# A change to a kernel

A Trainium2 kernel in raw Bass. Each change is traced through the code before it is run; then its result is given, and at the end why.

## The reference

~~~python
import numpy as np
import jax
import jax.numpy as jnp
def _softmax(x, axis=-1):
    return jax.nn.softmax(x, axis=axis)
def _gelu(x):
    return jax.nn.gelu(x, approximate=True)
def _silu(x):
    return jax.nn.silu(x)
def _sigmoid(x):
    return jax.nn.sigmoid(x)
def _layernorm(x, axis=-1, eps=1e-5):
    m = jnp.mean(x, axis=axis, keepdims=True)
    v = jnp.var(x, axis=axis, keepdims=True)
    return (x - m) / jnp.sqrt(v + eps)
def _scatter_add(tgt, idx, src, axis=0):
    return tgt.at[idx].add(src)
def _segment_sum(src, seg, n):
    return jax.ops.segment_sum(src, seg, n)
kernel_name = 'mk_adj_resnorm_d1_adj_64_16c427'
def setup_inputs(seed: int = 0):
    np.random.seed(seed)
    _w = jnp.asarray
    def _rec_inputs():
        import jax
        import jax.numpy as jnp
        _gk = jax.random.key(seed)
        x = -9.806e-05 + 1 * jax.random.normal(jax.random.fold_in(_gk, 1), (8192, 64), jnp.float32)
        _a = jax.random.bernoulli(jax.random.fold_in(_gk, 2), 0.00195312, (8192, 8192))
        _a = jnp.logical_or(_a, jnp.swapaxes(_a, -1, -2))
        _a = jnp.logical_or(_a, jnp.eye(8192, dtype=bool))
        _af = _a.astype(jnp.float32)
        adj = _af
        return x, adj
    x, adj = _rec_inputs()
    def _L0_gnn_setup():
        import jax, jax.numpy as jnp
        import numpy as np
        N, D_IN, D_OUT = (8192, 64, 64)
        MAX_NEIGH = 100
        DECAY = 0.5
        key = jax.random.key(seed)
        k1, k2, k3, k4 = jax.random.split(key, 4)
        stdv = 1.0 / np.sqrt(D_OUT)
        inputs = {'input': jax.random.normal(k1, (N, D_IN), dtype=jnp.float32), 'adj': jax.random.randint(k2, (N, N), 0, 2).astype(jnp.float32), 'weight': jax.random.uniform(k3, (D_IN, D_OUT), minval=-stdv, maxval=stdv, dtype=jnp.float32), 'bias': jax.random.uniform(k4, (D_OUT,), minval=-stdv, maxval=stdv, dtype=jnp.float32)}
        return inputs
    _L0_gnn_all = _L0_gnn_setup()
    _L0_gnn_in = {k: v for k, v in _L0_gnn_all.items() if k in ('weight', 'bias', )}
    del _L0_gnn_all
    return {
        "x": x,
        "adj": adj,
        "L0_gnn_weight": _L0_gnn_in["weight"],
        "L0_gnn_bias": _L0_gnn_in["bias"],
    }
def reference(x, adj, L0_gnn_weight, L0_gnn_bias):
    import jax
    import jax.numpy as jnp
    def _L0_gnn_ref(input, adj, weight, bias):
        import jax, jax.numpy as jnp
        import numpy as np
        N, D_IN, D_OUT = (8192, 64, 64)
        MAX_NEIGH = 100
        DECAY = 0.5
        support = input @ weight
        mask = (adj != 0).astype(support.dtype)
        rank = jnp.cumsum(mask, axis=1)
        deg = rank[:, -1:]
        k = jnp.minimum(deg, float(MAX_NEIGH))
        pos = rank - (deg - k)
        w = mask * jnp.where(pos > 0, DECAY ** (k - pos), 0.0)
        out = w @ support + bias
        return out
    x = _layernorm(x + _L0_gnn_ref(x, adj, L0_gnn_weight, L0_gnn_bias), axis=-1)
    return x
_drawn_inputs = setup_inputs
def setup_inputs(seed=0):
    import zlib
    import numpy as np
    out = dict(_drawn_inputs(seed))
    spreads = {}
    factors = {}
    for name, (base, spread) in spreads.items():
        noise = np.random.default_rng([zlib.crc32(name.encode()), seed]).standard_normal(out[name].shape)
        drawn = base * np.exp(spread * noise) if base else spread * noise
        out[name] = jnp.asarray(drawn.astype(out[name].dtype))
    for name, factor in factors.items():
        out[name] = (out[name] * factor).astype(out[name].dtype)
    return out
~~~

## The kernel

This version passes the check below. Parts that the changes do not touch are left out, as marked.

~~~python
def bass_decayed_graph_layernorm(nc, x_columns, adj_blocks, weight, bias, out):
    from contextlib import ExitStack
    from concourse import mybir
    fp32, bf16, fp16 = mybir.dt.float32, mybir.dt.bfloat16, mybir.dt.float16
    u16, i32 = mybir.dt.uint16, mybir.dt.int32
    ALU = mybir.AluOpType
    ACT = mybir.ActivationFunctionType
    AX = mybir.AxisListType
    P = 128
    D, N = x_columns.shape
    GROUPS, BLOCKS, ROWS = adj_blocks.shape[1], adj_blocks.shape[3], adj_blocks.shape[4]
    CHAINS = 2
    CS = range(CHAINS)
    SLABS = N // (ROWS * CHAINS)
    PAIRS = N // P // 2
    STEPS = SLABS * PAIRS
    BANK = 512
    HALVES = ROWS // BANK
    TILES = ROWS // P
    HI, LO, OVER = 0, 1, 2
    UNITS = 4
    MASKS = 7
# ... lines 23 to 30 stand in the diff
    MAX_NEIGH = 100
    OWN = 128
    START = 255
    SPENT = START - MAX_NEIGH
    ABSENT = OWN + SPENT
    ONE = (134 << 7) - 128
    SMALL = 127 - MAX_NEIGH
    TOP = 14
    BIAS, MANTISSA = 127, 23
    EPS = 1e-5
    HALF = N // 2
# ... lines 42 to 49 stand in the diff
        def sb(name, shape, dt):
            return ctx.enter_context(nc.sbuf_tensor(name, shape, dt))
        def pb(name, shape, dt):
            return ctx.enter_context(nc.psum_tensor(name, shape, dt))
        def sem(name):
# ... lines 55 to 75 stand in the diff
        sup_left = sb("sup_left", [P, CHAINS, PARTS, D], fp16)
        left_unscaled = sb("left_unscaled", [P, D], fp32)
        count_hi = sb("count_hi", [P, P], bf16)
# ... lines 79 to 85 stand in the diff
        halves = [sb(f"halves{c}", [P, TILES, 6], fp32) for c in CS]
        moments = [sb(f"moments{c}", [P, TILES, 2], fp32) for c in CS]
# ... lines 88 to 113 stand in the diff
        x_left_made = sem("x_left_made")
        sup_summed = sem("sup_summed")
        left_summed = sem("left_summed")
        step_kept = sem("step_kept")
        left_kept = sem("left_kept")
        scale_steps = sem("scale_steps")
        largest_found = sem("largest_found")
        turned_made = sem("turned_made")
        scales_spread = sem("scales_spread")
        scales_made = sem("scales_made")
# ... lines 124 to 135 stand in the diff
        left_weighed = sem("left_weighed")
        summed = [sem(f"summed{c}") for c in CS]
        sums_copied = [sem(f"sums_copied{c}") for c in CS]
        turns_made = [sem(f"turns_made{c}") for c in CS]
        norm_steps = [sem(f"norm_steps{c}") for c in CS]
        inverted = [sem(f"inverted{c}") for c in CS]
        stored = [sem(f"stored{c}") for c in CS]
        stored_last = [sem(f"stored_last{c}") for c in CS]
        def number(b, i):
            return 2 * i + (b == HI)
        rounds = []
        for i in range(STEPS):
            rounds += [(LO, i), (HI, i)]
            if i > 0 and i % PAIRS == 0:
                rounds.append((OVER, i // PAIRS - 1))
        rounds.append((OVER, SLABS - 1))
        def chains_of(b, i):
            return (1, 0) if b == LO and i > 1 and i % PAIRS == 1 else (0, 1)
        units = [(c, i, TWO) for i in range(0, STEPS - TWO, TWO) for c in CS]
        units += [(c, i, 1) for i in range(STEPS - TWO, STEPS) for c in CS]
        unit_of = {(c, i + k): (u, k) for u, (c, i, pairs) in enumerate(units) for k in range(pairs)}
        masks_made = [(i + k, c) for c, i, pairs in units for k in range(pairs)]
# ... lines 158 to 168 stand in the diff
        def _(sp):
            def load(u):
                c, i, pairs = units[u]
                if u >= UNITS:
                    c_before, i_before, pairs_before = units[u - UNITS]
                    sp.wait_ge(mask_ready[c_before], i_before + pairs_before)
                g, k = divmod(i, TWO)
# ... lines 176 to 198 stand in the diff
                  .then_inc(stored_last[c], 16)
            for c in CS:
                sp.wait_ge(stored[c], (SLABS - 1) * 16)
                sp.wait_ge(stored_last[c], 16)
        @block.gpsimd
        def _(pool):
            def step(made):
                made.then_inc(const_steps, 1)
            step(pool.memset(count_hi[:, :], 0.0))
            step(pool.memset(count_lo[:, :], 0.0))
# ... lines 209 to 234 stand in the diff
                               base=-D, pattern=[[-1, D]], channel_multiplier=1).then_inc(consts_made, 1)
            pool.memset(ones_f[:, :], 1.0).then_inc(consts_made, 1)
# ... lines 237 to 280 stand in the diff
                    .then_inc(inverted[c], 1)
            def store(slab, c):
# ... lines 283 to 301 stand in the diff
                    if slab > 0 and n == NORM_LAST[c]:
                        store(slab - 1, c)
            for c in CS:
# ... lines 305 to 315 stand in the diff
            act.wait_ge(left_summed, 1)
# ... lines 317 to 323 stand in the diff
                act.activation(wts_left[:, :].bitcast(u16), count[0][:, :], ACT.Relu,
                               bias=shift[:, 1:2], scale=float(OWN)).then_inc(left_weighed, 1)
# ... lines 326 to 335 stand in the diff
            for b, i in rounds:
                if b == OVER:
                    weigh_left(i)
                    continue
                for c in chains_of(b, i):
                    weigh(b, i, c)
                if i == 0 and b == HI:
                    act.wait_ge(scales_made, 1)
# ... lines 344 to 352 stand in the diff
            for c in CS:
                copy_sums(SLABS - 1, c)
        @block.vector
        def _(dve):
            def compare(i, c):
                j, (u, k) = i % MASKS, unit_of[c, i]
# ... lines 359 to 373 stand in the diff
                if i % PAIRS == 0:
                    dve.wait_ge(consts_made, CONSTS)
                    dve.tensor_scalar(of, of, start[WINDOW, 0:1], None, ALU.subtract).then_inc(carried[c], 1)
# ... lines 377 to 414 stand in the diff
            def take_scales():
                dve.wait_ge(scales_spread, 1)
# ... lines 417 to 442 stand in the diff
                for t in range(TILES):
                    now = dve.bn_stats(halves[c][:, t, :], y[c][:, t, :])
                now.then_inc(norm_steps[c], 1)
                dve.wait_ge(norm_steps[c], slab * NORM + STATS)
                for t in range(TILES):
                    now = dve.bn_aggr(moments[c][:, t, :], halves[c][:, t, :])
                now.then_inc(norm_steps[c], 1)
                dve.wait_ge(norm_steps[c], slab * NORM + MOMENTS)
                dve.tensor_scalar(var[c][:, :], moments[c][:, :, 1], EPS, None, ALU.add)\
                   .then_inc(norm_steps[c], 1)
            def norm_last(slab, c):
                dve.wait_ge(norm_steps[c], slab * NORM + VAR)
                dve.tensor_tensor(y[c][:, :, :], y[c][:, :, :],
                                  moments[c][:, :, 0:1].broadcast_to([P, TILES, D]), ALU.subtract)\
                   .then_inc(norm_steps[c], 1)
                dve.wait_ge(norm_steps[c], slab * NORM + CENTRED)
                dve.wait_ge(inverted[c], slab + 1)
# ... lines 460 to 486 stand in the diff
                lower_left(c)
            for i in range(STEPS):
                slab, n = divmod(i, PAIRS)
                wanted = compared_by(min(i + 1, STEPS - 1))
                for c in CS:
                    if i > 1:
# ... lines 493 to 507 stand in the diff
                        norm_first(slab - 1, c)
# ... lines 509 to 517 stand in the diff
                norm_first(SLABS - 1, c)
            for c in CS:
                norm_last(SLABS - 1, c)
        @block.tensor
        def _(pe):
            mm = nc.tensor.matmul
            def halves_of(t):
                return [t[:, h * BANK:(h + 1) * BANK] for h in range(HALVES)]
            def count_pair(b, i, c):
                m = mask[i % MASKS]
                counts = halves_of(count[c])
                if number(b, i) > 0:
                    pe.wait_ge(wts_ready[c], number(b, i))
                if b == LO:
                    if c == 0 and i > 1 and i % PAIRS == 1:
                        pe.wait_ge(left_weighed, i // PAIRS)
                    pe.wait_ge(mask_ready[c], i + 1)
                    for h in range(HALVES):
                        mm(counts[h], count_lo[:, :], m[:, LO, c, h * BANK:(h + 1) * BANK],
                           start=True, stop=False)
                    pe.wait_ge(carried[c], i + 1)
                for h in range(HALVES):
                    now = mm(counts[h], (count_all if b == LO else count_hi)[:, :],
                             m[:, HI, c, h * BANK:(h + 1) * BANK], start=b == HI, stop=True)
# ... lines 542 to 569 stand in the diff
                for h, sums_of in enumerate(halves_of(acc[c])):
# ... lines 571 to 582 stand in the diff
                if b == LO:
                    if n == 0:
                        return [(HI, i - 1)] if i > 0 else []
                    return [] if n == 1 else [(LO, i - 2), (HI, i - 2)] if n == 2 else [(HI, i - 1)]
# ... lines 587 to 607 stand in the diff
                    count_left_over(i)
                    continue
                for c in chains_of(b, i):
                    count_pair(b, i, c)
                    for of in added_after(b, i):
                        add_up(*of, c)
                if (b, i) == (LO, 0):
# ... lines 615 to 631 stand in the diff
    import concourse.bacc as bacc
    import numpy as np
    from concourse import mybir
    from concourse.bass_utils import run_bass_kernel_spmd
    P, GROUP, ROWS = 128, 4, 1024
    x, adj = np.asarray(inputs["x"]), np.asarray(inputs["adj"])
    n = x.shape[0]
    adj_blocks = adj.T.reshape(n // (P * GROUP), GROUP, P, n // ROWS, ROWS)[::-1, ::-1].transpose(3, 0, 2, 1, 4)
    laid_out = {
        "x_columns": x.T,
        "adj_blocks": adj_blocks,
        "weight": np.asarray(inputs["L0_gnn_weight"]),
        "bias": np.asarray(inputs["L0_gnn_bias"]),
# ... lines 645 to 651 left out
    out_shape = (n // ROWS, P, ROWS // P, x.shape[1])
# ... lines 653 to 656 left out
~~~

## The check

Each version is built for the chip and then run in the instruction-level simulator with its race detector on. The run must end, and the outputs must be finite and agree with the reference within bounds. A version can fail by a data race, a semaphore race, a deadlock, NaN or inf, wrong values, a read of memory that it has not written, or a refusal by the build. The simulator fills memory that was never written with NaN and refuses most reads of bytes that still belong to an earlier tile.

## Change 1, to the kernel above

~~~diff
--- before.py
+++ after.py
@@ -23,8 +23,7 @@
     AHEAD = [4, 3, 2, 1]
     TWO = 2
     WINDOW = slice(96, 128)
-    X_LOAD, X_MASK = 20, 28
-    WTS = 6
+    WTS = 3
     TAKE, NORM_FIRST, NORM_LAST = 2, (4, 6), (6, 8)
     PARTS = 2
     assert PARTS * D == P
@@ -42,8 +41,9 @@
     PREP = BANK // D
     PREPS = N // P // PREP
     KEPT = 5
-    CONSTS = 11
-    LEFT = 2 * PAIRS
+    CONSTS = 14
+    LEFT = 2 * PAIRS * CHAINS
+    assert LEFT == P
     ADDED, TURNED, STATS, MOMENTS, VAR, CENTRED, SCALED = range(1, 8)
     NORM = SCALED
     with ExitStack() as ctx:
@@ -55,21 +55,23 @@
             return ctx.enter_context(nc.semaphore(name))
         adj_ring = [sb(f"adj_ring{r}", [P, BLOCKS, ROWS], fp32) for r in range(UNITS)]
         mask = [sb(f"mask{i}", [P, 2, CHAINS, ROWS], bf16) for i in range(MASKS)]
-        left = sb("left", [P, ROWS], bf16)
-        rows = [sb(f"rows{i}", [P, ROWS], bf16) for i in range(2)]
-        wts = [[sb(f"wts{c}_{i}", [P, ROWS], bf16) for i in range(WTS)] for c in CS]
+        mask_rows = [sb(f"mask_rows{i}", [P, ROWS], bf16) for i in range(2)]
+        left_before = [sb(f"left_before{i}", [P, ROWS], bf16) for i in range(2)]
+        wts = [sb(f"wts{i}", [P, 2, CHAINS, ROWS], bf16) for i in range(WTS)]
         wts_left = sb("wts_left", [P, ROWS], bf16)
         x_cols = sb("x_cols", [P, HALF], fp32)
-        x_left = sb("x_left", [P, CHAINS, LEFT], fp32)
-        w_sb = sb("w_sb", [P, D], fp32)
-        largest = sb("largest", [P, PREPS + 1], fp32)
+        x_left = sb("x_left", [P, 2, PAIRS, 2, CHAINS], fp32)
+        w_both = sb("w_both", [P, 2, D], fp32)
+        largest = sb("largest", [P, PREPS], fp32)
         largest_row = sb("largest_row", [P, 1], fp32)
         exponent = sb("exponent", [1, 4], fp32)
-        scales = sb("scales", [P, 3], fp32)
+        scales = sb("scales", [P, 2 + CHAINS], fp32)
         ident = sb("ident", [P, P], fp32)
         both_parts = sb("both_parts", [P, D], fp32)
+        of_half = sb("of_half", [P, CHAINS, D], fp32)
         ones_f = sb("ones_f", [1, P], fp32)
         but_last = sb("but_last", [1, P], fp32)
+        of_chain = sb("of_chain", [1, CHAINS, P], fp32)
         shift = sb("shift", [P, 2], fp32)
         start = sb("start", [P, 1], fp32)
         support = sb("support", [P, PAIRS, 2, PARTS, D], fp16)
@@ -79,7 +81,8 @@
         count_lo = sb("count_lo", [P, P], bf16)
         count_all = sb("count_all", [P, P], bf16)
         count_left = sb("count_left", [P, P], bf16)
-        count_rows = sb("count_rows", [P, P], bf16)
+        count_before = sb("count_before", [P, P], bf16)
+        count_last = [sb(f"count_last{c}", [P, P], bf16) for c in CS]
         bias_sb = sb("bias_sb", [P, 1], fp32)
         sums = [sb(f"sums{c}", [P, ROWS], fp32) for c in CS]
         y = [sb(f"y{c}", [P, TILES, D], fp32) for c in CS]
@@ -88,26 +91,28 @@
         var = [sb(f"var{c}", [P, TILES], fp32) for c in CS]
         inv = [sb(f"inv{c}", [P, TILES], fp32) for c in CS]
         minus_half = sb("minus_half", [P, TILES], fp32)
-        left_adj = sums[1]
         count = [pb(f"count{c}", [P, ROWS], fp32) for c in CS]
         acc = [pb(f"acc{c}", [P, ROWS], fp32) for c in CS]
         prep_bank = [t[:, h * BANK:(h + 1) * BANK] for t in count + acc for h in range(HALVES)]
         kept = [t[:, h * BANK:(h + 1) * BANK] for t in sums for h in range(HALVES)]
         kept.append(y[0][:, :, :].rearrange("p t d -> p (t d)"))
-        left_bank, turned, spread_scales = acc[0][:, 0:D], acc[0][0:1, P:2 * P], acc[0][:, 2 * P:2 * P + 3]
-        prep_steps = [(quarter, b) for first in (0, 1) for b in (LO, HI) for quarter in (first, first + 2)]
+        left_bank, turned = acc[0][:, 0:D], acc[0][0:1, P:2 * P]
+        spread_scales = acc[0][:, 2 * P:2 * P + 2 + CHAINS]
+        prep_steps = [(b, n) for n in range(0, PAIRS // 2, 4) for b in (LO, HI)]
         def of_step(s, part):
-            quarter, b = prep_steps[s]
-            return support[:, quarter * PREP:(quarter + 1) * PREP, b, part, :]
+            b, n = prep_steps[s]
+            return support[:, :, b, part, :].rearrange("p (q n) d -> p q n d", q=2)[:, :, n:n + 4, :]
         def unscaled(s):
-            return (kept[s] if s < KEPT else prep_bank[s]).rearrange("p (t d) -> p t d", d=D)
-        all_scale, up_scale, down_scale = scales[:, 0:1], scales[:, 2:3], scales[:, 1:2]
-        def left_rows(c):
-            return slice(c * LEFT, (c + 1) * LEFT)
+            return (kept[s] if s < KEPT else prep_bank[s]).rearrange("p (n q d) -> p q n d", q=2, d=D)
+        down_scale, up_scale = scales[:, 0:1], scales[:, 1:2]
+        def turned_to(slab, c):
+            return acc[c][:, 0:BANK] if slab < SLABS - 1 else count[1][:, c * BANK:(c + 1) * BANK]
+        def left_scale(c):
+            return scales[:, 2 + c:3 + c]
         const_steps = sem("const_steps")
         consts_made = sem("consts_made")
         tables_made = sem("tables_made")
-        rows_cleared = sem("rows_cleared")
+        w_cleared = sem("w_cleared")
         w_loaded = sem("w_loaded")
         cols_loaded = sem("cols_loaded")
         bias_loaded = sem("bias_loaded")
@@ -124,12 +129,10 @@
         sup_upper = sem("sup_upper")
         sup_lower = sem("sup_lower")
         adj_loaded = [sem(f"adj_loaded{r}") for r in range(UNITS)]
-        left_loaded = sem("left_loaded")
         mask_ready = [sem(f"mask_ready{c}") for c in CS]
-        left_ready = sem("left_ready")
         carried = [sem(f"carried{c}") for c in CS]
-        last_kept = sem("last_kept")
-        row_saved = [sem(f"row_saved{i}") for i in range(MASKS)]
+        mask_rows_saved = [sem(f"mask_rows_saved{i}") for i in range(MASKS)]
+        left_before_saved = [sem(f"left_before_saved{i}") for i in range(WTS)]
         counted = [sem(f"counted{c}") for c in CS]
         wts_ready = [sem(f"wts_ready{c}") for c in CS]
         left_counted = sem("left_counted")
@@ -158,11 +161,8 @@
         def compared_by(i):
             j = min(STEPS, i + AHEAD[min(i // PAIRS, SLABS - 1)]) - 1
             return max(masks_made.index((j, c)) for c in CS) + 1
-        def x_of(slab, c):
-            part, column = divmod((c * SLABS + slab) * ROWS, HALF)
-            return slice(part * D, (part + 1) * D), column
-        def bias_rows(c):
-            return slice((1 - c) * D, (2 - c) * D)
+        def uses(k, i, ring, saved=False):
+            return len([j for j in range(k, i, ring) if not (saved and j % PAIRS == PAIRS - 1)])
         of_groups = adj_blocks.rearrange("s g p b r -> (s g) p b r")
         block = ctx.enter_context(nc.Block())
         @block.sync
@@ -176,23 +176,9 @@
                 sp.dma_start(adj_ring[u % UNITS][:, 0:2 * pairs, :],
                              of_groups[c * SLABS * GROUPS + g, :, 2 * k:2 * (k + pairs), :])\
                   .then_inc(adj_loaded[u % UNITS], 16)
-            def load_left(slab):
-                if slab > 0:
-                    sp.wait_ge(turns_made[1], slab)
-                else:
-                    sp.wait_ge(sup_lower, PREPS)
-                for c in CS:
-                    for k in range(2):
-                        for b, p in ((HI, P - 1), (LO, 0)):
-                            sp.dma_start(left_adj[4 * c + 2 * k + b::8, :],
-                                         adj_blocks[c * SLABS + slab, :, p, 2 * k + b, :])\
-                              .then_inc(left_loaded, 16)
-            sp.dma_start(x_cols[:, :], x_columns.rearrange("d (h n) -> h d n", n=HALF))\
-              .then_inc(cols_loaded, 16)
+            sp.dma_start(x_cols[:, :], x_columns.rearrange("d (h n) -> (d h) n", h=2)).then_inc(cols_loaded, 16)
             for u in range(len(units)):
                 load(u)
-                if u % PAIRS == X_LOAD:
-                    load_left(u // PAIRS)
             for c in CS:
                 sp.wait_ge(norm_steps[c], SLABS * NORM)
                 sp.dma_start(out[c * SLABS + SLABS - 1, :, :, :], y[c][:, :, :])\
@@ -209,26 +195,30 @@
             step(pool.memset(count_all[:, :], -1.0))
             step(pool.memset(ident[:, :], 0.0))
             step(pool.memset(both_parts[:, :], 0.0))
+            step(pool.memset(of_half[:, :, :], 0.0))
             step(pool.memset(but_last[:, :], 1.0))
+            step(pool.memset(of_chain[:, :, :], 0.0))
             step(pool.memset(shift[:, :], -float(OWN * ABSENT)))
             step(pool.memset(start[:, :], 0.0))
-            step(pool.memset(x_left[:, :, :], 0.0))
-            pool.wait_ge(const_steps, 9)
-            for t, later in ((count_hi, 0), (count_lo, 1)):
+            step(pool.memset(x_left[:, :, :, :, :], 0.0))
+            pool.wait_ge(const_steps, 11)
+            for t in (count_hi, count_lo):
                 step(pool.affine_select(out=t[:, :], in_=t[:, :], compare_op=ALU.is_ge, fill=-1.0,
-                                        base=later, pattern=[[1, P]], channel_multiplier=-1))
+                                        base=0, pattern=[[1, P]], channel_multiplier=-1))
             step(pool.affine_select(out=both_parts[:, :], in_=both_parts[:, :], compare_op=ALU.not_equal, fill=1.0,
                                     base=0, pattern=[[-1, D]], channel_multiplier=1))
-            pool.wait_ge(const_steps, 12)
-            for t, later in ((count_hi, 0), (count_lo, 1)):
+            pool.wait_ge(const_steps, 14)
+            for t in (count_hi, count_lo):
                 step(pool.affine_select(out=t[:, :], in_=t[:, :], compare_op=ALU.not_equal,
-                                        fill=float(OWN), base=-later, pattern=[[-1, P]],
-                                        channel_multiplier=1))
-            pool.wait_ge(const_steps, 14)
-            pool.memset(count_hi[:, P - 1:P], 0.0).then_inc(consts_made, 1)
-            pool.memset(count_lo[:, P - 1:P], -1.0 / OWN).then_inc(consts_made, 1)
-            pool.memset(count_all[:, P - 1:P], -1.0 / OWN).then_inc(consts_made, 1)
+                                        fill=float(OWN), base=0, pattern=[[-1, P]], channel_multiplier=1))
+            pool.wait_ge(const_steps, 16)
+            for t in (count_hi, count_lo, count_all):
+                pool.memset(t[:, P - 1:P], -1.0 / OWN).then_inc(consts_made, 1)
             pool.memset(but_last[0:1, P - 1:P], 0.0).then_inc(consts_made, 1)
+            for c in CS:
+                pool.memset(of_chain[0:1, c, c::CHAINS], 1.0).then_inc(consts_made, 1)
+                pool.affine_select(out=of_half[:, c, :], in_=of_half[:, c, :], compare_op=ALU.not_equal, fill=1.0,
+                                   base=-c, pattern=[[-2, D]], channel_multiplier=1).then_inc(consts_made, 1)
             pool.affine_select(out=ident[:, :], in_=ident[:, :], compare_op=ALU.not_equal, fill=1.0,
                                base=0, pattern=[[-1, P]], channel_multiplier=1).then_inc(consts_made, 1)
             pool.affine_select(out=both_parts[:, :], in_=both_parts[:, :], compare_op=ALU.not_equal, fill=1.0,
@@ -237,44 +227,34 @@
             pool.memset(minus_half[:, :], -0.5).then_inc(consts_made, 1)
             pool.affine_select(out=shift[:, 0:1], in_=shift[:, 0:1], compare_op=ALU.not_equal, fill=float(ONE),
                                base=1 - P, pattern=[[0, 1]], channel_multiplier=1).then_inc(consts_made, 1)
+            for c in CS:
+                step(pool.affine_select(out=shift[:, 1:2], in_=shift[:, 1:2], compare_op=ALU.not_equal,
+                                        fill=float(OWN * ((OWN + 1) * START - ABSENT)),
+                                        base=-(4 * (PAIRS - 1) + c), pattern=[[0, 1]], channel_multiplier=1))
+                pool.wait_ge(const_steps, 17 + c)
             pool.affine_select(out=start[:, :], in_=start[:, :], compare_op=ALU.not_equal, fill=float(START),
                                base=1 - P, pattern=[[0, 1]], channel_multiplier=1).then_inc(consts_made, 1)
-            pool.memset(sup_left[:, :, :, :], 0.0).then_inc(consts_made, 1)
-            for t in rows:
-                pool.memset(t[:, :], 0.0).then_inc(rows_cleared, 1)
             pool.wait_ge(consts_made, CONSTS)
             pool.wait_ge(cols_loaded, 16)
-            for c in CS:
-                for h in range(2):
-                    if c + h > 0:
-                        pool.wait_ge(x_left_made, 2 * c + h)
-                    pool.tensor_copy(x_left[h * D:(h + 1) * D, c, h * PAIRS:(h + 1) * PAIRS]
-                                     .rearrange("d (k a) -> d k a", a=2),
-                                     x_cols[h * D:(h + 1) * D, :]
-                                     .rearrange("d (k a) -> d k a", a=2 * P)[:, :, ::2 * P - 1])\
-                        .then_inc(x_left_made, 1)
-            pool.wait_ge(x_left_made, 4)
-            step(pool.memset(count_left[:, :], 0.0))
-            step(pool.memset(count_rows[:, :], 0.0))
-            steps = 16
-            pool.wait_ge(const_steps, steps)
+            for h in range(2):
+                for b in (HI, LO):
+                    column = (1 - b) * P + P - 1
+                    pool.tensor_copy(x_left[:, h, h * PAIRS // 2:(h + 1) * PAIRS // 2, b, :],
+                                     x_cols[:, column::2 * P].rearrange("p (k c) -> p k c", c=1)
+                                     .broadcast_to([P, PAIRS // 2, CHAINS])).then_inc(x_left_made, 1)
+            for t in [count_left, count_before] + count_last:
+                step(pool.memset(t[:, :], 0.0))
+            pool.wait_ge(const_steps, 22)
             def fill(at, value, base, pattern):
-                step(pool.affine_select(out=at, in_=at, compare_op=ALU.not_equal, fill=value,
-                                        base=base, pattern=pattern, channel_multiplier=1))
-            for c in CS:
-                own = count_left[:, left_rows(c)].rearrange("p (k a) -> p k a", a=4)
-                by_pair = count_rows[:, left_rows(c)].rearrange("p (k a) -> p k a", a=2)
-                for at, value, base, pattern in (
-                        (own, OWN + 1.0, 5 - P - 4 * c, [[8, GROUPS], [1, 4]]),
-                        (own[:, 1:GROUPS, 0], 1.0, 8 - P - 4 * c, [[8, GROUPS - 1]]),
-                        (own[:, :, 2], 1.0, 6 - P - 4 * c, [[8, GROUPS]]),
-                        (by_pair[:, :, 1], -1.0, 2 - LEFT - c, [[2, PAIRS]]),
-                        (by_pair[:, 1:PAIRS, 0], -1.0, 2 - LEFT - c, [[2, PAIRS - 1]]),
-                        (by_pair[:, 0:1, 0], 1.0, -(95 + 32 * c), [[0, 1]])):
-                    fill(at, value, base, pattern)
-                    steps += 1
-                    pool.wait_ge(const_steps, steps)
-            pool.memset(minus_half[:, :], -0.5).then_inc(tables_made, 1)
+                return pool.affine_select(out=at, in_=at, compare_op=ALU.not_equal, fill=value,
+                                          base=base, pattern=pattern, channel_multiplier=1)
+            of_pair = count_before.rearrange("p (k b c) -> p k b c", b=2, c=CHAINS)
+            step(fill(of_pair[:, 0:PAIRS - 1, HI, :], OWN + 1.0, -4 - 2 * LO, [[-4, PAIRS - 1], [-1, CHAINS]]))
+            pool.wait_ge(const_steps, 23)
+            fill(of_pair[:, 1:PAIRS, LO, :], 1.0, -4, [[-4, PAIRS - 1], [-1, CHAINS]]).then_inc(tables_made, 1)
+            fill(count_left[:, :], float(OWN), 0, [[-1, P]]).then_inc(tables_made, 1)
+            for c in CS:
+                fill(count_last[c][:, 2 * LO + c:2 * LO + c + 1], 1.0, 1 - P, [[0, 1]]).then_inc(tables_made, 1)
             def invert(slab, c):
                 pool.wait_ge(norm_steps[c], slab * NORM + VAR)
                 pool.tensor_tensor(inv[c][:, :], var[c][:, :], minus_half[:, :], ALU.pow)\
@@ -283,19 +263,28 @@
                 pool.wait_ge(norm_steps[c], slab * NORM + SCALED)
                 pool.dma_start(out[c * SLABS + slab, :, :, :], y[c][:, :, :])\
                     .then_inc(stored[c], 16)
-            def save_row(i):
+            def at_pair(t, n):
+                k = PAIRS - 1 - n
+                return t[4 * k:4 * k + 4, :]
+            def save_mask_rows(i):
                 slab, n = divmod(i, PAIRS)
                 if n == 0 and slab >= 2:
                     pool.wait_ge(left_counted, slab - 1)
-                if i == 0:
-                    pool.wait_ge(rows_cleared, 2)
                 for c in CS:
                     pool.wait_ge(carried[c], i + 1)
-                pool.dma_start(rows[slab % 2][CHAINS * n:CHAINS * (n + 1), :],
-                               mask[i % MASKS][P - 1:P, HI, :, :]).then_inc(row_saved[i % MASKS], 16)
+                pool.dma_start(at_pair(mask_rows[slab % 2], n), mask[i % MASKS][P - 1:P, :, :, :])\
+                    .then_inc(mask_rows_saved[i % MASKS], 16)
+            def save_left_before(i):
+                slab, n = divmod(i, PAIRS)
+                for c in CS:
+                    pool.wait_ge(wts_ready[c], number(HI, i) + 1)
+                pool.dma_start(at_pair(left_before[slab % 2], n), wts[i % WTS][P - 1:P, :, :, :])\
+                    .then_inc(left_before_saved[i % WTS], 16)
             for i in range(STEPS):
                 slab, n = divmod(i, PAIRS)
-                save_row(i)
+                save_mask_rows(i)
+                if n > 0:
+                    save_left_before(i - 1)
                 for c in CS:
                     if slab > 0 and n == NORM_FIRST[c]:
                         invert(slab - 1, c)
@@ -305,11 +294,10 @@
                 invert(SLABS - 1, c)
         @block.scalar
         def _(act):
+            act.wait_ge(w_cleared, 1)
             for h in range(2):
-                act.dma_start(w_sb[h * D:(h + 1) * D, :], weight).then_inc(w_loaded, 16)
-            for h in range(2):
-                act.dma_start(bias_sb[h * D:(h + 1) * D, :], bias.rearrange("(d a) -> d a", a=1))\
-                   .then_inc(bias_loaded, 16)
+                act.dma_start(w_both[h::2, 1 - h, :], weight).then_inc(w_loaded, 16)
+            act.dma_start(bias_sb[D:P, :], bias.rearrange("(d a) -> d a", a=1)).then_inc(bias_loaded, 16)
             for s in range(KEPT):
                 act.wait_ge(sup_summed, s + 1)
                 act.activation(kept[s], prep_bank[s], ACT.Copy).then_inc(step_kept, 1)
@@ -317,7 +305,9 @@
             act.activation(left_unscaled[:, :], left_bank, ACT.Copy).then_inc(left_kept, 1)
             def weigh(b, i, c):
                 act.wait_ge(counted[c], number(b, i) + 1)
-                act.activation(wts[c][number(b, i) % WTS][:, :].bitcast(u16), count[c][:, :], ACT.Relu,
+                if b == LO and i >= WTS and uses(i % WTS, i, WTS, True):
+                    act.wait_ge(left_before_saved[i % WTS], 16 * uses(i % WTS, i, WTS, True))
+                act.activation(wts[i % WTS][:, b, c, :].bitcast(u16), count[c][:, :], ACT.Relu,
                                bias=shift[:, 0:1], scale=float(OWN)).then_inc(wts_ready[c], 1)
             def weigh_left(slab):
                 act.wait_ge(left_counted, slab + 1)
@@ -326,10 +316,9 @@
             def copy_sums(slab, c):
                 act.wait_ge(summed[c], slab + 1)
                 if slab == 0:
-                    act.wait_ge(bias_loaded, 32)
-                of = bias_rows(c)
-                act.activation(sums[c][of, :], acc[c][of, :], ACT.Identity, bias=bias_sb[of, 0:1],
-                               scale=scales[of, 1:2]).then_inc(sums_copied[c], 1)
+                    act.wait_ge(bias_loaded, 16)
+                act.activation(sums[c][D:P, :], acc[c][D:P, :], ACT.Identity, bias=bias_sb[D:P, 0:1],
+                               scale=down_scale[D:P, :]).then_inc(sums_copied[c], 1)
             def make_upper(s):
                 act.activation(of_step(s, 0), unscaled(s), ACT.Copy, scale=up_scale).then_inc(sup_upper, 1)
             act.wait_ge(consts_made, CONSTS)
@@ -344,9 +333,8 @@
                     for s in range(PREPS):
                         make_upper(s)
                     for c in CS:
-                        of = left_rows(c)
-                        act.activation(sup_left[of, c, 0, :], left_unscaled[of, :], ACT.Copy,
-                                       scale=scales[of, 0:1]).then_inc(sup_upper, 1)
+                        act.activation(sup_left[:, c, 0, :], left_unscaled[:, :], ACT.Copy,
+                                       scale=left_scale(c)).then_inc(sup_upper, 1)
                 if b == LO and i > 1 and i % PAIRS == 1:
                     for c in CS:
                         copy_sums(i // PAIRS - 1, c)
@@ -359,15 +347,10 @@
                 if i >= MASKS:
                     for d in CS:
                         dve.wait_ge(counted[d], number(HI, i - MASKS) + 1)
-                    dve.wait_ge(row_saved[j], (i // MASKS) * 16)
+                    dve.wait_ge(mask_rows_saved[j], (i // MASKS) * 16)
                 dve.wait_ge(adj_loaded[u % UNITS], (u // UNITS + 1) * 16)
                 dve.tensor_scalar(mask[j][:, :, c, :], adj_ring[u % UNITS][:, 2 * k:2 * k + 2, :],
                                   0.0, None, ALU.not_equal).then_inc(mask_ready[c], 1)
-            def compare_left(slab):
-                dve.wait_ge(left_loaded, (slab + 1) * 128)
-                if slab > 0:
-                    dve.wait_ge(left_counted, slab)
-                dve.tensor_scalar(left[:, :], left_adj[:, :], 0.0, None, ALU.not_equal).then_inc(left_ready, 1)
             def carry(i, c):
                 of = mask[i % MASKS][WINDOW, HI, c, :]
                 dve.wait_ge(mask_ready[c], i + 1)
@@ -377,38 +360,28 @@
                 else:
                     e = number(LO, i - 1)
                     dve.wait_ge(wts_ready[c], e + 1)
-                    dve.tensor_tensor(of, of, wts[c][e % WTS][WINDOW, :], ALU.subtract).then_inc(carried[c], 1)
-            def keep_last(slab, c):
-                e = number(LO, (slab + 1) * PAIRS - 1)
-                dve.wait_ge(wts_ready[c], e + 1)
-                dve.wait_ge(rows_cleared, 2)
-                dve.tensor_copy(rows[slab % 2][64 + 32 * c:96 + 32 * c, :], wts[c][e % WTS][WINDOW, :])\
-                   .then_inc(last_kept, 1)
+                    dve.tensor_tensor(of, of, wts[(i - 1) % WTS][WINDOW, LO, c, :], ALU.subtract).then_inc(carried[c], 1)
             def find_largest(s):
                 if s < KEPT:
                     dve.wait_ge(step_kept, s + 1)
                 else:
                     dve.wait_ge(sup_summed, s + 1)
-                dve.tensor_reduce(largest[:, s:s + 1], unscaled(s), AX.XY, ALU.max,
-                                  apply_absolute_value=True).then_inc(scale_steps, 1)
-            def find_largest_left():
-                dve.wait_ge(left_kept, 1)
-                dve.tensor_reduce(largest[:, PREPS:PREPS + 1], left_unscaled[:, :], AX.X, ALU.max,
+                dve.tensor_reduce(largest[:, s:s + 1], kept[s] if s < KEPT else prep_bank[s], AX.X, ALU.max,
                                   apply_absolute_value=True).then_inc(scale_steps, 1)
             def find_scales():
-                dve.wait_ge(scale_steps, PREPS + 1)
+                dve.wait_ge(scale_steps, PREPS)
                 dve.tensor_reduce(largest_row[:, :], largest[:, :], AX.X, ALU.max).then_inc(largest_found, 1)
                 dve.wait_ge(turned_made, 1)
                 dve.tensor_reduce(exponent[:, 0:1], turned, AX.X, ALU.max).then_inc(scale_steps, 1)
-                dve.wait_ge(scale_steps, PREPS + 2)
+                dve.wait_ge(scale_steps, PREPS + 1)
                 bits = exponent[:, :].bitcast(i32)
                 dve.tensor_scalar(bits[:, 1:2], bits[:, 0:1], 255 << MANTISSA, None, ALU.bitwise_and)\
                    .then_inc(scale_steps, 1)
-                dve.wait_ge(scale_steps, PREPS + 3)
+                dve.wait_ge(scale_steps, PREPS + 2)
                 least = TOP << MANTISSA
                 dve.tensor_scalar(bits[:, 3:4], bits[:, 1:2], float(least), float((SMALL - TOP) << MANTISSA),
                                   ALU.max, ALU.add).then_inc(scale_steps, 1)
-                dve.wait_ge(scale_steps, PREPS + 4)
+                dve.wait_ge(scale_steps, PREPS + 3)
                 dve.tensor_scalar(bits[:, 2:3], bits[:, 3:4], -1.0,
                                   float((2 * BIAS + SMALL) << MANTISSA), ALU.mult, ALU.add)\
                    .then_inc(scale_steps, 1)
@@ -417,26 +390,25 @@
                 dve.tensor_copy(scales[:, :], spread_scales).then_inc(scales_made, 1)
             def lower(s):
                 dve.wait_ge(sup_upper, s + 1)
-                dve.scalar_tensor_tensor(out=of_step(s, 1), in0=unscaled(s), scalar=up_scale,
-                                         in1=of_step(s, 0), op0=ALU.mult, op1=ALU.subtract)\
-                   .then_inc(sup_lower, 1)
+                for q in range(2):
+                    now = dve.scalar_tensor_tensor(out=of_step(s, 1)[:, q, :, :], in0=unscaled(s)[:, q, :, :],
+                                                   scalar=up_scale, in1=of_step(s, 0)[:, q, :, :],
+                                                   op0=ALU.mult, op1=ALU.subtract)
+                now.then_inc(sup_lower, 1)
             def lower_left(c):
-                of = left_rows(c)
                 dve.wait_ge(sup_upper, PREPS + 1 + c)
-                dve.scalar_tensor_tensor(out=sup_left[of, c, 1, :], in0=left_unscaled[of, :],
-                                         scalar=scales[of, 0:1], in1=sup_left[of, c, 0, :],
+                dve.scalar_tensor_tensor(out=sup_left[:, c, 1, :], in0=left_unscaled[:, :],
+                                         scalar=left_scale(c), in1=sup_left[:, c, 0, :],
                                          op0=ALU.mult, op1=ALU.subtract).then_inc(sup_lower, 1)
-            def add_x(slab, c):
-                of, column = x_of(slab, c)
+            def copy_sums(slab, c):
                 dve.wait_ge(summed[c], slab + 1)
-                dve.scalar_tensor_tensor(out=sums[c][of, :], in0=acc[c][of, :], scalar=scales[of, 1:2],
-                                         in1=x_cols[of, column:column + ROWS], op0=ALU.mult, op1=ALU.add)\
+                dve.tensor_scalar(sums[c][0:D, :], acc[c][0:D, :], down_scale[0:D, :], None, ALU.mult)\
                    .then_inc(norm_steps[c], 1)
             def take_turned(slab, c):
                 dve.wait_ge(turns_made[c], slab + 1)
                 if slab > 0:
                     dve.wait_ge(stored[c], slab * 16)
-                dve.tensor_copy(y[c][:, :, :], acc[c][:, 0:BANK].rearrange("p (t d) -> p t d", d=D))\
+                dve.tensor_copy(y[c][:, :, :], turned_to(slab, c).rearrange("p (t d) -> p t d", d=D))\
                    .then_inc(norm_steps[c], 1)
             def norm_first(slab, c):
                 dve.wait_ge(norm_steps[c], slab * NORM + TURNED)
@@ -460,27 +432,29 @@
                 dve.tensor_tensor(y[c][:, :, :], y[c][:, :, :],
                                   inv[c][:, :].rearrange("p (t a) -> p t a", a=1).broadcast_to([P, TILES, D]),
                                   ALU.mult).then_inc(norm_steps[c], 1)
+            dve.memset(w_both[:, :, :], 0.0).then_inc(w_cleared, 1)
             done = 0
             def compare_upto(wanted):
                 nonlocal done
                 while done < wanted:
                     compare(*masks_made[done])
                     done += 1
+            for s in range(2):
+                find_largest(s)
             compare_upto(2)
-            for s in range(4):
+            for s in range(2, KEPT):
                 find_largest(s)
             compare_upto(3)
             for c in CS:
                 carry(0, c)
+            find_largest(KEPT)
             compare_upto(4)
-            for s in range(4, PREPS):
+            for s in range(KEPT + 1, PREPS):
                 find_largest(s)
-            find_largest_left()
             find_scales()
             for c in CS:
                 carry(1, c)
             take_scales()
-            compare_upto(6)
             for s in range(PREPS):
                 lower(s)
             for c in CS:
@@ -493,15 +467,10 @@
                         carry(i, c)
                     if c == 0:
                         compare_upto(min(wanted, done + (wanted - done) // 2))
-                if slab > 0 and n == 0:
-                    for c in CS:
-                        keep_last(slab - 1, c)
                 compare_upto(wanted)
-                if n == X_MASK:
-                    compare_left(slab)
                 for c in CS:
                     if slab > 0 and n == 1:
-                        add_x(slab - 1, c)
+                        copy_sums(slab - 1, c)
                     if slab > 0 and n == TAKE:
                         take_turned(slab - 1, c)
                     if slab > 0 and n == NORM_FIRST[c]:
@@ -509,9 +478,7 @@
                     if slab > 0 and n == NORM_LAST[c]:
                         norm_last(slab - 1, c)
             for c in CS:
-                keep_last(SLABS - 1, c)
-            for c in CS:
-                add_x(SLABS - 1, c)
+                copy_sums(SLABS - 1, c)
             for c in CS:
                 take_turned(SLABS - 1, c)
             for c in CS:
@@ -542,28 +509,32 @@
                 now.then_inc(counted[c], 1)
             def count_left_over(slab):
                 pe.wait_ge(wts_ready[0], number(HI, min((slab + 1) * PAIRS, STEPS - 1)) + 1)
-                pe.wait_ge(tables_made, 1)
-                pe.wait_ge(left_ready, slab + 1)
-                pe.wait_ge(last_kept, CHAINS * (slab + 1))
+                pe.wait_ge(tables_made, 2 + CHAINS)
+                last = (slab + 1) * PAIRS - 1
+                pe.wait_ge(wts_ready[1], number(HI, last) + 1)
                 for k in range(MASKS):
-                    pe.wait_ge(row_saved[k], len(range(k, (slab + 1) * PAIRS, MASKS)) * 16)
-                for h, counts in enumerate(halves_of(count[0])):
-                    mm(counts, count_left[:, :], left[:, h * BANK:(h + 1) * BANK], start=True, stop=False)
-                for h, counts in enumerate(halves_of(count[0])):
-                    now = mm(counts, count_rows[:, :], rows[slab % 2][:, h * BANK:(h + 1) * BANK],
-                             start=False, stop=True)
+                    pe.wait_ge(mask_rows_saved[k], uses(k, last + 1, MASKS) * 16)
+                for k in range(WTS):
+                    pe.wait_ge(left_before_saved[k], uses(k, last, WTS, True) * 16)
+                for table, moved in ((count_left, mask_rows[slab % 2]), (count_before, left_before[slab % 2])):
+                    for h, counts in enumerate(halves_of(count[0])):
+                        mm(counts, table[:, :], moved[:, h * BANK:(h + 1) * BANK],
+                           start=table is count_left, stop=False)
+                for c in CS:
+                    for h, counts in enumerate(halves_of(count[0])):
+                        now = mm(counts, count_last[c][:, :], wts[last % WTS][:, HI, c, h * BANK:(h + 1) * BANK],
+                                 start=False, stop=c == CHAINS - 1)
                 now.then_inc(left_counted, 1)
             def add_up(b, i, c):
                 slab, n = divmod(i, PAIRS)
-                e = number(b, i)
                 if i == 0:
                     pe.wait_ge(sup_lower, PREPS + CHAINS)
-                pe.wait_ge(wts_ready[c], e + 1)
+                pe.wait_ge(wts_ready[c], number(b, i) + 1)
                 if b == LO and n == 0 and slab > 0:
                     pe.wait_ge(norm_steps[c], (slab - 1) * NORM + TURNED)
                 for h, sums_of in enumerate(halves_of(acc[c])):
                     mm(sums_of, support[:, n, b, :, :].rearrange("p s d -> p (s d)"),
-                       wts[c][e % WTS][:, h * BANK:(h + 1) * BANK],
+                       wts[i % WTS][:, b, c, h * BANK:(h + 1) * BANK],
                        start=b == LO and n == 0, stop=False, skip_group_check=True)
             def add_up_left(slab, c):
                 pe.wait_ge(left_weighed, slab + 1)
@@ -571,12 +542,19 @@
                     now = mm(sums_of, sup_left[:, c, :, :].rearrange("p s d -> p (s d)"),
                              wts_left[:, h * BANK:(h + 1) * BANK], start=False, stop=True, skip_group_check=True)
                 now.then_inc(summed[c], 1)
+            def turn_x(slab, c):
+                for t in range(TILES):
+                    column = slab * ROWS + t * P
+                    mm(turned_to(slab, c)[:, t * D:(t + 1) * D], x_cols[:, column:column + P], of_half[:, c, :],
+                       start=True, stop=False, skip_group_check=True)
             def turn_sums(slab, c):
                 pe.wait_ge(sums_copied[c], slab + 1)
                 pe.wait_ge(norm_steps[c], slab * NORM + ADDED)
+                if slab < SLABS - 1:
+                    turn_x(slab, c)
                 for t in range(TILES):
-                    now = mm(acc[c][:, t * D:(t + 1) * D], sums[c][:, t * P:(t + 1) * P], both_parts[:, :],
-                             start=True, stop=True)
+                    now = mm(turned_to(slab, c)[:, t * D:(t + 1) * D], sums[c][:, t * P:(t + 1) * P],
+                             both_parts[:, :], start=False, stop=True, skip_group_check=True)
                 now.then_inc(turns_made[c], 1)
             def added_after(b, i):
                 n = i % PAIRS
@@ -587,21 +565,18 @@
                 return [] if n < 2 else [(LO, i - 1), (HI, i - 1), (LO, i)] if n == 2 else [(LO, i)]
             pe.wait_ge(w_loaded, 32)
             pe.wait_ge(cols_loaded, 16)
-            for s in range(0, PREPS, 2):
-                for t in range(PREP):
-                    for now in (s, s + 1):
-                        quarter, b = prep_steps[now]
-                        part, tile = divmod(N // P - 1 - 2 * (quarter * PREP + t) - b, HALF // P)
-                        part = slice(part * D, (part + 1) * D)
-                        column = tile * P + (1 if b == LO else 0)
-                        last = mm(prep_bank[now][:, t * D:(t + 1) * D], x_cols[part, column:column + P],
-                                  w_sb[part, :], start=True, stop=True)
-                        if t == PREP - 1:
-                            last.then_inc(sup_summed, 1)
+            for s, (b, n) in enumerate(prep_steps):
+                for t in range(4):
+                    column = HALF - (2 * (n + t) + b + 1) * P
+                    now = mm(prep_bank[s][:, t * P:(t + 1) * P], x_cols[:, column:column + P],
+                             w_both[:, :, :].rearrange("p q d -> p (q d)"), start=True, stop=True)
+                now.then_inc(sup_summed, 1)
             pe.wait_ge(x_left_made, 4)
             pe.wait_ge(step_kept, KEPT)
-            mm(left_bank, x_left[:, :, :].rearrange("p c k -> p (c k)"), w_sb[:, :], start=True, stop=True)\
-                .then_inc(left_summed, 1)
+            for h in range(2):
+                now = mm(left_bank, x_left[:, h, :, :, :].rearrange("p k b c -> p (k b c)"), w_both[:, 1 - h, :],
+                         start=h == 0, stop=h == 1)
+            now.then_inc(left_summed, 1)
             pe.wait_ge(consts_made, CONSTS)
             for b, i in rounds:
                 if b == OVER:
@@ -615,17 +590,22 @@
                     pe.wait_ge(largest_found, 1)
                     nc.tensor.transpose(turned, largest_row[:, :], ident[:, :]).then_inc(turned_made, 1)
                 if (b, i) == (HI, 0):
-                    pe.wait_ge(scale_steps, PREPS + 5)
-                    mm(spread_scales[:, 0:2], ones_f[:, :], exponent[:, 2:4], start=True, stop=True)
-                    mm(spread_scales[:, 2:3], but_last[:, :], exponent[:, 2:3], start=True, stop=True)\
+                    pe.wait_ge(scale_steps, PREPS + 4)
+                    mm(spread_scales[:, 0:1], ones_f[:, :], exponent[:, 3:4], start=True, stop=True)
+                    for c in CS:
+                        mm(spread_scales[:, 2 + c:3 + c], of_chain[:, c, :], exponent[:, 2:3], start=True, stop=True)
+                    mm(spread_scales[:, 1:2], but_last[:, :], exponent[:, 2:3], start=True, stop=True)\
                         .then_inc(scales_spread, 1)
                 if i > 1 and i % PAIRS == 1:
                     for c in CS:
                         (add_up_left if b == LO else turn_sums)(i // PAIRS - 1, c)
             for c in CS:
                 add_up(HI, STEPS - 1, c)
+            pe.wait_ge(wts_ready[1], number(HI, STEPS - 1) + 1)
+            turn_x(SLABS - 1, 0)
             for c in CS:
                 add_up_left(SLABS - 1, c)
+            turn_x(SLABS - 1, 1)
             for c in CS:
                 turn_sums(SLABS - 1, c)
 def kernel(**inputs):
~~~

### Trace

1. Hunks in order.
- Constants: `WTS = 3`, `CONSTS = 14`, `LEFT = 128`; X_LOAD and X_MASK go.
- Buffers: `left` and `rows` become `mask_rows` and `left_before`. `wts` becomes a ring of 3 holding both b and both chains. `w_both`, `of_half`, `of_chain`, `count_before` and `count_last` are new.
- PSUM views: `turned_to` names acc[c] bank 0, or a count[1] bank for the last slab.
- Semaphores: `left_loaded`, `left_ready`, `last_kept`, `rows_cleared` and `row_saved` go. `w_cleared`, `mask_rows_saved` and `left_before_saved` arrive.
- sync: `load_left` goes, and x is laid out as (d h).
- gpsimd: new tables, two DMA saves per pair.
- scalar: weight load after a clear, new ring wait, bias on D:P.
- vector: `compare_left`, `keep_last` and `add_x` go, `copy_sums` comes.
- tensor: left-over count from three sources, `turn_x` adds x through PSUM.

2. Do the gpsimd counts close? Clearing memsets are hi, lo, all, ident, both_parts, of_half, but_last, of_chain, shift, start, x_left = 11. Then 3 selects give 14, 2 give 16, the shift pair gives 17 and 18, four table memsets give 22, and one fill gives 23. `consts_made`: 3 + 1 + 4 + ident, both_parts, ones_f, minus_half, shift, start = 14. `tables_made`: 1 + 1 + 2 = 4 = `2 + CHAINS`. All match.

3. Space. N = 8192, PAIRS = 32, SLABS = 4, and a group holds 4 blocks. Bytes per partition: adj_ring 65536, mask 57344, mask_rows and left_before 8192, wts 24576, wts_left 2048, x_cols 16384. That is 174080. Adding x_left 1024, support 16384, sums 8192 and y 4096 gives 203776. The small tiles are w_both 512, ident 512, both_parts 256, of_half 512, ones_f and but_last 1024, of_chain 1024, sup_left 512, left_unscaled 256, seven count tables 1792, statistics and inverses 640, minus_half 32, and the scales, shift, start, bias and largest group 84. Total 210932. The Trainium skill's page "SBUF — State Buffer" puts the usable space near 208 KiB = 212992. About 2 KB remains; small padding fits.

4. Do support and x agree? x_cols partition 2d+h holds half h. `w_both[h::2, 1 - h, :]` puts half 1 in q=0, which is pairs 0..15. For n=0, b=HI the column is 4096-128, tile 31 of the half, so node tile 63. For n=15, b=LO it is tile 0. The x_left columns are 255 (HI) and 127 (LO), both row 127. `w_both` is cleared on the vector queue, and scalar waits on `w_cleared` before the DMAs. This agrees.

5. Does the carry still count? With V the remaining value, row 127 of mask HI becomes m-V. Column 127 of `count_hi`, `count_lo` and `count_all` is -1/OWN, so HI gives V-sumHI and LO gives V-sumHI-sumLO. `but_last` zeroes up_scale at row 127, so the carry value multiplies zero support. The arithmetic holds.

6. Can the ring of 3 be overwritten early? `weigh(LO, i)` waits on `left_before_saved[i % WTS]`. At i=3, `uses(0, 3, 3, True)` = 1, so it waits for 16, the save of pair 0. At i=34 the previous user 31 is excluded, and its left-over read is covered because scalar runs `weigh_left(0)`, which waits on `left_counted`, before round 34. HI of the same i comes later on the scalar queue. The vector carry's read of pair i-1 precedes the PE count that allows later weighing.

7. Which rows do the saves fill? `at_pair` gives `k = PAIRS - 1 - n` and rows 4k..4k+3. `save_mask_rows(i)` runs for every n: n=0 fills 124..127, n=15 fills 64..67, n=31 fills 0..3. All 128 rows of mask_rows are filled.
`if n > 0: save_left_before(i - 1)` saves n-1. At n=1 it saves pair 0 to rows 124..127, at n=16 pair 15 to rows 64..67, and at n=31 pair 30 with k=1 to rows 4..7. Pair 31 is never saved: at i=32, n=0 and the branch is skipped. `uses(..., True)` drops `j % PAIRS == PAIRS - 1` as well, so this is by design. Rows 0..3 of left_before get nothing.

8. Does anything else write those rows? The old code cleared its `rows` by `pool.memset(t[:, :], 0.0).then_inc(rows_cleared, 1)`. That memset is removed and no replacement names left_before. The later gpsimd loop clears `[count_left, count_before] + count_last`, which are tables, not moving operands. Slabs 2 and 3 reuse the two buffers and also fill rows 4..127 only.

9. Are the rows read? `mm(counts, table[:, :], moved[:, h * BANK:(h + 1) * BANK], ...)` with `moved = left_before[slab % 2]` takes all 128 partitions. count_before has nonzero rows from 4 up: the HI fill solves p = 6+4k+c, the LO fill p = 4+4k+c. Rows 0..3 of the table are zero, but the matmul still reads the operand there. Never-written memory is NaN, and zero times NaN does not vanish. The slab 0 left-over reads rows 0..3 in all columns. This is certain on every schedule, at round (OVER, 0).

10. Are the table values right otherwise? HI wants OWN·m+V: 128(m-V)+129V, with V from LO of the pair before. Pair 0 takes 255 from `shift[:, 1:2]` at rows 124 and 125. LO wants OWN·m plus V after HI of the same pair, coefficient 1; pair 31 comes from `count_last[c]` at column 2+c. The values are right apart from the unfilled rows.

11. Does x survive in `turn_sums`? `turn_x` issues eight matmuls into columns t*64 of one bank, each `start=True`; then sums are added with `start=False`. The Trainium skill's page "PSUM — Partial Sum Buffer" says a first_mm matmul clears the written bits over the whole 2 KiB bank on its quadrants. After t=7 only columns 448..511 have their bits set. The sums matmuls for t=0..6 then overwrite, dropping x there. This is a second fault, giving wrong finite values, and it comes after step 9.

12. Bank order for the last slab: `turn_x(SLABS - 1, 0)` writes count[1] after `wts_ready[1]` reaches its last value, so scalar has finished reading it. `turn_x` on acc for earlier slabs follows both copies through `sums_copied` and ADDED. No conflict is seen.

13. Weighing. Two certain faults stand. The first met is PE reading rows 0..3 of left_before, never written, in the first left-over count; the lost x comes later. The NaN is there, but the fault is the unwritten read. The forecast is failure by a read of never-written memory, with a NaN report as the nearest alternative.

Verdict before the run: it reads memory that it has not written, or goes out of bounds (chance of passing: 3 in 100).

### Result

The version failed with a data race.

~~~text
PsumBankConflict: PSUM bank conflict (core 0): PE WRITE(acc0) and the earlier Activation READ(acc0) both use PSUM bank 4, partitions 0-31, and nothing orders them: the earlier instruction is Activation instruction #9 and engine PE is only synchronized with Activation instructions through #8.
Prior Instruction I-1212 : ACT Activation wait:S[left_summed]>=1 out=[dt.float32@left_unscaled_set:[[64, 128], [1, 64]]] in=[dt.float32@acc0_set:[[1024, 128], [1, 64]], 0, 1, 0] func=ActivationFunctionType.Copy  update:S[left_kept]++1
Current Instruction I-4882 :  PE Matmult wait:S[largest_found]>=1 out=[dt.float32@acc0_set+128:[[1024, 1], [1, 128]]] in=[dt.float32@ident_set:[[128, 128], [1, 128]], dt.float32@largest_row_set:[[1, 128], [1, 1]]] start_tensor_calc=True stop_tensor_calc=True is_transpose=True tile_size=(128, 32) tile_position=(0, 0)  update:S[turned_made]++1
~~~

## Trying a fix

PE's transpose into `turned` writes acc0 columns 128..255; Activation's copy of `left_bank` reads columns 0..63. Both lie in bank 4, and both touch partitions 0-31. The transpose waits on `largest_found`, which formerly followed `find_largest_left` and its wait on `left_kept`. The change deleted that function, so PE knows Activation only through #8, while the copy is #9. A repair must order the copy before the transpose; PE waiting on `left_kept` also orders `left_unscaled`, through `scales_made`, before Activation rereads it. Two faults would follow, as steps 9 and 11 say: rows 0..3 of both `left_before` buffers need zeros that PE awaits, and in `turn_x` only the first matmul per bank may clear written bits.

~~~diff
--- before.py
+++ after.py
@@ -256,4 +256,6 @@
             for c in CS:
                 fill(count_last[c][:, 2 * LO + c:2 * LO + c + 1], 1.0, 1 - P, [[0, 1]]).then_inc(tables_made, 1)
+            for t in left_before:
+                pool.memset(t[0:4, :], 0.0).then_inc(tables_made, 1)
             def invert(slab, c):
                 pool.wait_ge(norm_steps[c], slab * NORM + VAR)
@@ -510,5 +512,5 @@
             def count_left_over(slab):
                 pe.wait_ge(wts_ready[0], number(HI, min((slab + 1) * PAIRS, STEPS - 1)) + 1)
-                pe.wait_ge(tables_made, 2 + CHAINS)
+                pe.wait_ge(tables_made, 4 + CHAINS)
                 last = (slab + 1) * PAIRS - 1
                 pe.wait_ge(wts_ready[1], number(HI, last) + 1)
@@ -547,5 +549,5 @@
                     column = slab * ROWS + t * P
                     mm(turned_to(slab, c)[:, t * D:(t + 1) * D], x_cols[:, column:column + P], of_half[:, c, :],
-                       start=True, stop=False, skip_group_check=True)
+                       start=t == 0, stop=False, skip_group_check=True)
             def turn_sums(slab, c):
                 pe.wait_ge(sums_copied[c], slab + 1)
@@ -588,4 +590,5 @@
                         add_up(*of, c)
                 if (b, i) == (LO, 0):
+                    pe.wait_ge(left_kept, 1)
                     pe.wait_ge(largest_found, 1)
                     nc.tensor.transpose(turned, largest_row[:, :], ident[:, :]).then_inc(turned_made, 1)
~~~

The copy needs only `left_summed`, which PE raises before the rounds, so the new wait cannot close a cycle. `tables_made` now reaches 6, equal to `4 + CHAINS`; the zeroed rows 0..3 are disjoint from the saved rows 4..127. With `start=t == 0`, later `turn_x` tiles find clear bits and overwrite, and the sums then add. No space is added. The main risk is another ordering that the deleted waits supplied, or a value error hidden until now. Chance of passing: 77 in 100.

The patched version passed the check.

The run confirms that the patched program orders the copy before the transpose and passes; it was not run on a chip. The patch cures the fault and keeps the change; its wait on `left_kept` puts back the order that the old code had through `find_largest_left`. The zeroed rows and `start=t == 0` mend what steps 9 and 11 found, but no run tested either alone.

## Why change 1 failed

The deciding rule is in the message and in the Trainium skill's page "PSUM — Partial Sum Buffer": guard by bank and quadrant, not by address. Before the change `find_scales` waited for `PREPS + 1` steps, and the extra one came from the reduction of the copied rows. The `step_kept` wait covers only the five earlier copies.

A chip is exposed too: that page says an overlapping TensorE write and ScalarE read raise `PSUM_COLLISION` and can return wrong data, here in `left_unscaled`. Whether this schedule overlaps them was not run.

The trace in hindsight. No step visited the removed `find_largest_left`. Step 1 passed over it, and step 12 checked bank order only for `turn_x` and the last slab. Searching the printed code for `left_kept` after the change leaves its declaration and its increment, with no waiter. The aliases `left_bank` and `turned` are printed side by side, and the transpose stands in round (LO, 0), ahead of the first (OVER, 0).

Step 13's "first met" was therefore wrong. The unwritten rows 0..3 of `left_before` (steps 7 to 9) and the repeated `start=True` (step 11) follow from the code but come later, and the failing run stopped before either. The patched version clears those rows and uses `start=t == 0`, so it has neither. The counts in step 2 and the total of 210932 bytes in step 3 recount correctly.

To carry over. When an instruction is removed together with its wait, list each semaphore it waited on and see who else relied on that wait through its own increment. For PSUM, compare the remaining accesses of different engines by bank and quadrant, even where their columns are disjoint.
